# A change to a kernel

A Trainium2 kernel in Tile. Each change is traced through the code before it is run; then its result is given, and at the end why.

## The inputs

From the reference program:

~~~python
kernel_name = 'mk_adj_preln_d4_adj_512_fc15c1'
~~~

The reference program's inputs, by name, type and shape:

~~~text
x: float32 [64, 256, 512]
adj: float32 [64, 256, 256]
L0_gnn_W: float32 [512, 512]
L0_gnn_a: float32 [1024, 1]
L1_gnn_kernel: float32 [512, 512]
L1_gnn_bias: float32 [512]
L2_gnn_kernel: float32 [512, 512]
L3_gnn_W: float32 [512, 1024]
~~~

## The kernel

This version passes the check below.

~~~python
import math
from contextlib import ExitStack
import concourse.bass as bass
import concourse.tile as tile
from concourse import mybir
from concourse._compat import with_exitstack
from concourse.masks import make_identity
F32 = mybir.dt.float32
AF = mybir.ActivationFunctionType
ALU = mybir.AluOpType
AX = mybir.AxisListType
P = 128
EPS_LN = 1e-5
EPS_DEG = 1e-6
ALPHA = 0.2
NEG_INF = -9000000000000000.0
HOP = 0.25
APART = 12.0
STRETCH = 1.1
SPARE = 0.3
A11, A12, A22, S1, S2, S4, S3 = range(7)
B11, B21, B22, T1, T2, T3, T4N = range(7)
class Op:
    def __init__(self, eng, us, fn, tiles, due, urgent):
        self.eng, self.us, self.fn, self.tiles = eng, us, fn, tiles
        self.due, self.urgent = due, urgent
        self.deps, self.heirs = set(), set()
class Plan:
    def __init__(self):
        self.ops, self.writer, self.readers = [], {}, {}
    def add(self, eng, us, fn, reads, writes, tiles, due, urgent):
        if eng not in ("PE", "DMA"):
            us *= STRETCH
        op = Op(eng, us, fn, tiles, due, urgent)
        for k in reads:
            op.deps |= self.writer.get(k, set())
        for k in writes:
            op.deps |= self.writer.get(k, set()) | self.readers.get(k, set())
        for k in reads:
            self.readers.setdefault(k, set()).add(op)
        for k in writes:
            self.writer[k] = {op}
            self.readers[k] = set()
        self.ops.append(op)
        return op
    def place(self, buffers):
        for i, op in enumerate(self.ops):
            op.at, op.waits, op.ready = i, len(op.deps), 0.0
            for d in op.deps:
                d.heirs.add(op)
            for t in op.tiles:
                t.uses += 1
        for op in reversed(self.ops):
            for h in op.heirs:
                op.due = min(op.due, h.due - (HOP if h.eng != op.eng else 0.0))
            op.due -= op.us
        free = {op.eng: 0.0 for op in self.ops}
        waiting = {e: [op for op in self.ops if op.eng == e and not op.waits] for e in free}
        slots = {tag: [0.0] * n for tag, n in buffers.items()}
        def buffers_for(op):
            at, got = 0.0, {}
            for t in op.tiles:
                for t in [t] + t.partners:
                    if t.slot is None and t not in got:
                        held = [k for u, k in got.items() if u.tag == t.tag]
                        best = min(
                            (s, k) for k, s in enumerate(slots[t.tag] + [math.inf])
                            if k not in held
                        )
                        if best[0] == math.inf:
                            return None
                        at, got[t] = max(at, best[0] + HOP), best[1]
            return (at if got else 0.0), got
        for _ in self.ops:
            choice = None
            for eng, ops in waiting.items():
                here = None
                for op in ops:
                    got = buffers_for(op)
                    if got is None:
                        continue
                    ready = max(op.ready, got[0])
                    spare = SPARE if eng == "PE" else 0.0
                    rank = (max(free[eng], ready + spare), not op.urgent, op.due, op.at)
                    if here is None or rank < here[0]:
                        here = (rank, max(free[eng], ready), op, got[1])
                if here and (choice is None or (here[1], here[0]) < (choice[1], choice[0])):
                    choice = here
            assert choice, "no instruction can start"
            _, start, op, got = choice
            waiting[op.eng].remove(op)
            op.start, end = start, start + op.us
            free[op.eng] = start + op.us / 3 if op.eng == "DMA" else end
            for t, k in got.items():
                t.slot = k
                slots[t.tag][k] = math.inf
            for t in op.tiles:
                t.uses -= 1
                t.last = max(t.last, end)
                if not t.uses:
                    slots[t.tag][t.slot] = t.last
            for h in op.heirs:
                h.waits -= 1
                h.ready = max(h.ready, end + (HOP if h.eng != op.eng else 0.0))
                if not h.waits:
                    waiting[h.eng].append(h)
    def emit(self):
        for op in sorted(self.ops, key=lambda op: (op.start, op.at)):
            op.fn()
class Buffered:
    def __init__(self, shape, tag, name):
        self.shape, self.tag, self.name = shape, tag, name
        self.uses, self.slot, self.last, self.tile, self.partners = 0, None, 0.0, None, []
@with_exitstack
def kernel_body(
    ctx: ExitStack,
    tc: tile.TileContext,
    x: bass.AP,
    adj: bass.AP,
    w0: bass.AP,
    a0: bass.AP,
    w1: bass.AP,
    b1: bass.AP,
    w2: bass.AP,
    w3: bass.AP,
    out: bass.AP,
):
    nc = tc.nc
    B, N, F = x.shape
    O = w0.shape[1]
    NC = N // P
    FC = F // P
    FH = FC // 2
    OH = O // 2
    PSUM = bass.MemoryType.PSUM
    assert NC == 2
    const = ctx.enter_context(tc.tile_pool(name="const", bufs=1))
    sb = ctx.enter_context(tc.tile_pool(name="sb", bufs=1))
    ps = ctx.enter_context(tc.tile_pool(name="ps", bufs=1, space=PSUM))
    plan = Plan()
    class Tiles:
        def __init__(self, name, due):
            self.name, self.due, self.tiles = name, due, {}
        def declare(self, name, shape, pool=None, tag=None):
            tag = pool or tag or name
            self.tiles[name] = Buffered(shape, tag, f"{name}_{self.name}")
        def together(self, first, second):
            self.tiles[first].partners.append(self.tiles[second])
        def __getitem__(self, name):
            t = self.tiles[name]
            if t.tile is None:
                t.tile = (ps if t.tag == "ps" else sb).tile(
                    t.shape, F32, tag=f"{t.tag}{t.slot}", bufs=1, name=t.name
                )
            return t.tile
        def op(self, eng, us, fn, reads=(), writes=(), urgent=False):
            if eng == "DMA":
                us = 2.0 + us / 150.0
            named = [k.split(".")[0] for k in list(reads) + list(writes)]
            tiles = [self.tiles[n] for n in dict.fromkeys(named) if n in self.tiles]
            mine = lambda ks: [k if k[0] == "=" else (self.name, k) for k in ks]
            plan.add(eng, us, lambda: fn(self), mine(reads), mine(writes), tiles, self.due, urgent)
    ident = const.tile([P, P], F32, name="ident")
    eye = const.tile([P, NC, N], F32, name="eye")
    minus_half = const.tile([P, NC], F32, name="minus_half")
    bias = const.tile([P, O], F32, name="bias")
    wa = const.tile([P, 2, F], F32, name="wa")
    wb = [const.tile([P, 7, FH, OH], F32, name=f"wb{n}") for n in range(5)]
    def spread(to, col):
        nc.tensor.transpose(to, col.to_broadcast([P, P]), ident)
    def constants():
        op = Tiles("c", 0.0).op
        op("POOL", 0.6, lambda g: make_identity(nc, ident), (), ["=ident"])
        op("POOL", 0.1, lambda g: nc.gpsimd.memset(minus_half, -0.5), (), ["=half"])
        def put_eye(g):
            nc.gpsimd.memset(eye, 0.0)
            for c in range(NC):
                nc.gpsimd.tensor_copy(eye[:, c, c * P : (c + 1) * P], ident)
        op("POOL", 1.1, put_eye, ["=ident"], ["=eye"])
        op("DMA", 256, lambda g: nc.sync.dma_start(
            bias, b1.rearrange("(u o) -> u o", u=1).to_broadcast([P, O])), (), ["=bias"])
    def logit_weights():
        me = Tiles("l", 0.0)
        op, declare = me.op, me.declare
        declare("wa_col", [P, 2, FC])
        for k in range(FC):
            declare(f"w0{k}", [P, O], tag="junk")
            op("DMA", 256, lambda g, k=k: nc.sync.dma_start(
                g[f"w0{k}"], w0[k * P : (k + 1) * P, :]), (), [f"w0{k}"])
        for j in range(2):
            declare(f"a{j}", [P, O], tag="off")
            op("DMA", 256, lambda g, j=j: nc.sync.dma_start(
                g[f"a{j}"],
                a0[j * O : (j + 1) * O, :].rearrange("o u -> u o").to_broadcast([P, O])),
               (), [f"a{j}"])
        for k in range(FC):
            for j in range(2):
                declare(f"junk{j}{k}", [P, O], tag="junk")
                op("DVE", 0.77, lambda g, j=j, k=k: nc.vector.scalar_tensor_tensor(
                    g[f"junk{j}{k}"], g[f"w0{k}"], 1.0, g[f"a{j}"], ALU.mult, ALU.mult,
                    accum_out=g["wa_col"][:, j, k : k + 1]),
                   [f"w0{k}", f"a{j}"], [f"junk{j}{k}", f"wa_col.{j}"])
        for j in range(2):
            declare(f"pw{j}", [P, F], "ps")
            def go(g, j=j):
                for k in range(FC):
                    spread(g[f"pw{j}"][:, k * P : (k + 1) * P], g["wa_col"][:, j, k : k + 1])
            op("PE", 0.6, go, [f"wa_col.{j}", "=ident"], [f"pw{j}"])
            op("ACT", 0.59, lambda g, j=j: nc.scalar.copy(wa[:, j, :], g[f"pw{j}"]),
               [f"pw{j}"], [f"=wa{j}"])
    def weight_sums(op, n, b12):
        w = wb[n]
        key = lambda i: b12 if i is None else f"=wb{n}.{i}"
        part = lambda g, i: g[b12] if i is None else w[:, i]
        for to, i, j in ((T1, None, B11), (T2, B22, T1), (T3, B22, None), (T4N, B21, T2)):
            op("POOL", 1.28, lambda g, to=to, i=i, j=j: nc.gpsimd.tensor_tensor(
                w[:, to], part(g, i), part(g, j), ALU.subtract),
               [key(i), key(j)], [key(to)])
    def weight(n, w):
        me = Tiles(f"w{n}", 0.0)
        me.declare("b12", [P, FH, OH], tag="b12")
        for at, i, j in ((B11, 0, 0), (None, 0, 1), (B22, 1, 1), (B21, 1, 0)):
            block = w[i * FH * P : (i + 1) * FH * P, j * OH : (j + 1) * OH].rearrange(
                "(k p) o -> p k o", p=P
            )
            me.op("DMA", 256, lambda g, at=at, block=block: nc.sync.dma_start(
                g["b12"] if at is None else wb[n][:, at], block),
                  (), ["b12" if at is None else f"=wb{n}.{at}"])
        weight_sums(me.op, n, "b12")
    def last_weight():
        me = Tiles("w3", 0.0)
        op, declare = me.op, me.declare
        for n in range(2):
            declare(f"b12_{n}", [P, FH, OH], tag="b12")
        for c in range(O // P):
            j, o = divmod(c * P, OH)
            declare(f"w3n{c}", [P, 2 * F], tag="h")
            op("DMA", 512, lambda g, c=c: nc.sync.dma_start(
                g[f"w3n{c}"], w3[c * P : (c + 1) * P, :]), (), [f"w3n{c}"])
            for n in range(2):
                for i in range(NC):
                    pw = f"pw{c}{n}{i}"
                    declare(pw, [P, FH, P], "ps")
                    def go(g, c=c, n=n, i=i, pw=pw):
                        for k in range(FH):
                            f0 = n * F + (i * FH + k) * P
                            nc.tensor.transpose(
                                g[pw][:, k], g[f"w3n{c}"][:, f0 : f0 + P], ident
                            )
                    op("PE", 0.23, go, [f"w3n{c}", "=ident"], [pw])
                    at = (B21 if i else B11) if j == 0 else (B22 if i else None)
                    key = f"b12_{n}" if at is None else f"=wb{3 + n}.{at}"
                    op("ACT", 0.38, lambda g, n=n, at=at, o=o, pw=pw: nc.scalar.copy(
                        (g[f"b12_{n}"] if at is None else wb[3 + n][:, at])[:, :, o : o + P],
                        g[pw]), [pw], [key])
        for n in range(2):
            weight_sums(op, 3 + n, f"b12_{n}")
    def quarter(t, i, j):
        return t[:, i, j * OH : (j + 1) * OH]
    def graph(b):
        me = Tiles(str(b), APART * b)
        op, declare, together = me.op, me.declare, me.together
        XS = ["xs.00", "xs.01", "xs.10", "xs.11"]
        declare("xs", [P, NC, F])
        declare("a_nat", [P, NC, N])
        op("DMA", 512, lambda g: nc.sync.dma_start(
            g["xs"], x[b].rearrange("(c p) f -> p c f", p=P)), (), XS)
        op("DMA", 256, lambda g: nc.sync.dma_start(
            g["a_nat"], adj[b].rearrange("(c p) m -> p c m", p=P)), (), ["a_nat"])
        def norm(l, scale=None):
            st, mv, rs, nb, h = (f"{n}{l}" for n in ("stats", "mv", "rstd", "nb", "h"))
            declare(st, [P, NC, 6], tag="stats")
            declare(mv, [P, NC, 2], tag="mv")
            declare(rs, [P, NC], tag="rstd")
            declare(nb, [P, NC], tag="nb")
            declare(h, [P, NC, F], tag="h")
            for c in range(NC):
                op("DVE", 0.69, lambda g, c=c: nc.vector.bn_stats(g[st][:, c, :], g["xs"][:, c, :]),
                   XS[2 * c : 2 * c + 2], [f"{st}.{c}"])
                op("DVE", 0.18, lambda g, c=c: nc.vector.bn_aggr(g[mv][:, c, :], g[st][:, c, :]),
                   [f"{st}.{c}"], [f"{mv}.{c}"])
            op("POOL", 0.31, lambda g: nc.gpsimd.tensor_scalar_add(g[rs], g[mv][:, :, 1], EPS_LN),
               [f"{mv}.0", f"{mv}.1"], [rs])
            op("POOL", 0.72, lambda g: nc.gpsimd.tensor_tensor(g[rs], g[rs], minus_half, ALU.pow),
               [rs, "=half"], [rs])
            if scale is not None:
                op("DVE", 0.2, lambda g: nc.vector.tensor_tensor(g[rs], g[rs], g[scale], ALU.mult),
                   [rs, scale], [rs])
            op("DVE", 0.3, lambda g: nc.vector.scalar_tensor_tensor(
                g[nb], g[mv][:, :, 0], -1.0, g[rs], ALU.mult, ALU.mult),
               [f"{mv}.0", f"{mv}.1", rs], [nb])
            for c in range(NC):
                op("ACT", 0.81, lambda g, c=c: nc.scalar.activation(
                    g[h][:, c, :], g["xs"][:, c, :], AF.Relu, bias=g[nb][:, c : c + 1],
                    scale=g[rs][:, c : c + 1]), XS[2 * c : 2 * c + 2] + [nb, rs], [f"{h}.{c}"])
        def left_sums(lo, hi, xw, tag):
            declare(xw, [P, 7, FH, P], tag=tag)
            put = lambda *n: [f"{xw}.{i}" for i in n]
            op("ACT", 0.59, lambda g: nc.scalar.copy(
                g[xw][:, A12 : A22 + 1].rearrange("p h k n -> p k h n"),
                g[hi].rearrange("p k (h n) -> p k h n", h=NC)), [hi], put(A12, A22), urgent=True)
            op("ACT", 0.38, lambda g: nc.scalar.copy(g[xw][:, A11], g[lo][:, :, :P]),
               [lo], put(A11), urgent=True)
            op("DVE", 0.43, lambda g: nc.vector.tensor_tensor(
                g[xw][:, S1], g[lo][:, :, P:], g[xw][:, A22], ALU.add),
               [lo] + put(A22), put(S1), urgent=True)
            op("DVE", 0.43, lambda g: nc.vector.tensor_tensor(
                g[xw][:, S2], g[xw][:, S1], g[xw][:, A11], ALU.subtract),
               put(S1, A11), put(S2), urgent=True)
            for i, o in ((A22, S3), (A12, S4)):
                op("POOL", 0.85, lambda g, i=i, o=o: nc.gpsimd.tensor_tensor(
                    g[xw][:, o], g[xw][:, i], g[xw][:, S2], ALU.subtract),
                   put(i, S2), put(o), urgent=True)
        def aggregate(h, moving, l):
            for half in range(2):
                pt = f"pt{l}_{half}"
                declare(pt, [P, FH, N], "ps")
                def go(g, half=half, pt=pt):
                    for kk in range(FH):
                        k = half * FH + kk
                        for c in range(NC):
                            nc.tensor.matmul(
                                g[pt][:, kk, :],
                                lhsT=g[h][:, c, k * P : (k + 1) * P],
                                rhs=g[moving][:, c, :],
                                start=(c == 0),
                                stop=(c == NC - 1),
                            )
                op("PE", 1.73, go, [f"{h}.0", f"{h}.1", moving], [pt])
            together(f"pt{l}_0", f"pt{l}_1")
            left_sums(f"pt{l}_0", f"pt{l}_1", f"xw{l}", "xw")
        PLACE = {(0, 0): 0, (0, 1): 1, (1, 1): 2}
        def project(operands, l, keep, keep_us, total, last):
            kept = f"c{l}"
            declare(kept, [P, 3, OH], tag="c")
            for t in "zyv":
                declare(f"p{t}{l}", [P, OH], "ps")
            def product(bank, left, right, start):
                t = f"p{bank}{l}"
                ends = len(operands) * FH - 1
                def go(g):
                    for i, (xw, n_w) in enumerate(operands):
                        for k in range(FH):
                            at = i * FH + k
                            nc.tensor.matmul(
                                g[t],
                                lhsT=g[xw][:, left, k],
                                rhs=wb[n_w][:, right, k],
                                start=start and at == 0,
                                stop=at == ends,
                                skip_group_check=True,
                            )
                op("PE", 0.864 * len(operands), go,
                   [f"{xw}.{left}" for xw, _ in operands] + [f"=wb{n_w}.{right}" for _, n_w in operands]
                   + ([] if start else [t]), [t])
            def snap(bank, i, j):
                eng, fn = keep(i, j)
                at = PLACE[i, j]
                op(eng, keep_us, lambda g: fn(g, g[kept][:, at], g[f"p{bank}{l}"]),
                   [f"p{bank}{l}", "=bias"], [f"{kept}.{i}{j}"], urgent=True)
            def add(bank, i, j):
                at = PLACE[i, j]
                op("DVE", total[0], lambda g: total[1](g, i, g[kept][:, at], g[f"p{bank}{l}"]),
                   [f"p{bank}{l}", f"{kept}.{i}{j}"], [f"{kept}.{i}{j}"], urgent=True)
            product("z", A11, B11, True)
            snap("z", 0, 0)
            product("v", S1, T1, True)
            product("z", S2, T2, False)
            snap("z", 0, 1)
            product("y", A12, B21, True)
            add("y", 0, 0)
            product("z", S3, T3, False)
            snap("z", 1, 1)
            add("v", 1, 1)
            product("z", A22, T4N, False)
            last(f"pz{l}")
            product("v", S4, B22, False)
            add("v", 0, 1)
        def plain_keep(i, j):
            return "ACT", lambda g, to, block: nc.scalar.copy(to, block)
        plain_total = (0.43, lambda g, i, to, block: nc.vector.tensor_tensor(to, block, to, ALU.add))
        def both(t):
            return t[:, 0:2].rearrange("p a o -> p (a o)")
        def pieces(l):
            kept = f"c{l}"
            return (
                (1, "xs.10", lambda g: g[f"pz{l}"], [f"pz{l}"], lambda g: quarter(g["xs"], 1, 0), ["xs.10"], 256),
                (1, "xs.11", lambda g: g[kept][:, 2], [f"{kept}.11"], lambda g: quarter(g["xs"], 1, 1), ["xs.11"], 256),
                (0, "xs.0", lambda g: both(g[kept]), [f"{kept}.00", f"{kept}.01"], lambda g: g["xs"][:, 0, :], ["xs.00", "xs.01"], 512),
            )
        declare("pa", [P, NC, N], "ps")
        def transpose_a(g):
            for m in range(NC):
                for c in range(NC):
                    nc.tensor.transpose(
                        g["pa"][:, m, c * P : (c + 1) * P],
                        g["a_nat"][:, c, m * P : (m + 1) * P], ident
                    )
        op("PE", 0.45, transpose_a, ["a_nat", "=ident"], ["pa"])
        declare("aT", [P, NC, N])
        op("ACT", 0.59, lambda g: nc.scalar.copy(g["aT"], g["pa"]), ["pa"], ["aT"], urgent=True)
        declare("deg", [P, NC])
        declare("dh", [P, NC])
        declare("rdeg", [P, NC])
        norm(0)
        op("DVE", 0.67, lambda g: nc.vector.tensor_reduce(g["deg"], g["a_nat"], AX.X, ALU.add),
           ["a_nat"], ["deg"])
        op("POOL", 0.36, lambda g: nc.gpsimd.tensor_scalar_add(g["dh"], g["deg"], 1.0), ["deg"], ["dh"])
        op("POOL", 0.72, lambda g: nc.gpsimd.tensor_tensor(g["dh"], g["dh"], minus_half, ALU.pow),
           ["dh", "=half"], ["dh"])
        op("DVE", 0.18, lambda g: nc.vector.tensor_scalar_max(g["rdeg"], g["deg"], EPS_DEG),
           ["deg"], ["rdeg"])
        op("DVE", 0.18, lambda g: nc.vector.reciprocal(g["rdeg"], g["rdeg"]), ["rdeg"], ["rdeg"])
        declare("lg", [P, 2, NC])
        for j in range(2):
            for c in range(NC):
                declare(f"junk{j}{c}", [P, F], tag="junk")
                op("DVE", 0.77, lambda g, j=j, c=c: nc.vector.scalar_tensor_tensor(
                    g[f"junk{j}{c}"], g["h0"][:, c, :], 1.0, wa[:, j, :], ALU.mult, ALU.mult,
                    accum_out=g["lg"][:, j, c : c + 1]),
                   [f"h0.{c}", f"=wa{j}"], [f"junk{j}{c}", f"lg.{j}{c}"])
        declare("pl", [P, N], "ps")
        def spread_logits(g):
            for c in range(NC):
                spread(g["pl"][:, c * P : (c + 1) * P], g["lg"][:, 0, c : c + 1])
        op("PE", 0.23, spread_logits, ["lg.00", "lg.01", "=ident"], ["pl"])
        declare("e", [P, NC, N], tag="mva")
        for c in range(NC):
            op("ACT", 0.47, lambda g, c=c: nc.scalar.activation(
                g["e"][:, c, :], g["pl"], AF.Identity, bias=g["lg"][:, 1, c : c + 1]),
               ["pl", f"lg.1{c}"], [f"e.{c}"], urgent=True)
        E = ["e.0", "e.1"]
        declare("off", [P, NC, N])
        op("DVE", 0.48, lambda g: nc.vector.tensor_scalar(
            g["off"], g["aT"], 0.5, NEG_INF, ALU.is_le, ALU.mult), ["aT"], ["off"])
        op("DVE", 0.69, lambda g: nc.vector.scalar_tensor_tensor(
            g["e"], g["e"], ALPHA, g["e"], ALU.mult, ALU.max), E, E)
        op("DVE", 0.69, lambda g: nc.vector.scalar_tensor_tensor(
            g["e"], g["aT"], 0.5, g["e"], ALU.is_gt, ALU.mult), E + ["aT"], E)
        op("DVE", 0.69, lambda g: nc.vector.tensor_tensor(g["e"], g["e"], g["off"], ALU.add),
           E + ["off"], E)
        declare("top", [P, NC])
        op("DVE", 0.68, lambda g: nc.vector.tensor_reduce(g["top"], g["e"], AX.X, ALU.max, negate=True),
           E, ["top"])
        declare("den", [P, NC])
        for c in range(NC):
            op("ACT", 0.69, lambda g, c=c: nc.scalar.activation(
                g["e"][:, c, :], g["e"][:, c, :], AF.Exp, bias=g["top"][:, c : c + 1],
                accum_out=g["den"][:, c : c + 1]), [f"e.{c}", "top"], [f"e.{c}", f"den.{c}"])
        op("DVE", 0.17, lambda g: nc.vector.reciprocal(g["den"], g["den"]),
           ["den.0", "den.1"], ["den.0", "den.1"])
        for c in range(NC):
            op("DVE", 0.37, lambda g, c=c: nc.vector.tensor_scalar_mul(
                g["e"][:, c, :], g["e"][:, c, :], g["den"][:, c : c + 1]),
               [f"e.{c}", f"den.{c}"], [f"e.{c}", "e"])
        aggregate("h0", "e", 0)
        def elu0(i, key, y, y_keys, to, to_keys, n, tag):
            us = 0.42 if n == 256 else 0.61
            ex = f"ex{tag}"
            declare(ex, [P, n], tag=f"ex{n}")
            op("ACT", us, lambda g: nc.scalar.activation(g[ex], y(g), AF.Relu, scale=-1.0),
               y_keys, [ex], urgent="pz0" in y_keys)
            op("ACT", us, lambda g: nc.scalar.activation(g[ex], g[ex], AF.Exp, scale=-1.0), [ex], [ex])
            us = 0.43 if n == 256 else 0.69
            op("DVE", us, lambda g: nc.vector.scalar_tensor_tensor(
                to(g), y(g), 0.0, to(g), ALU.max, ALU.add), y_keys + to_keys, to_keys,
               urgent="pz0" in y_keys)
            op("DVE", us, lambda g: nc.vector.scalar_tensor_tensor(
                to(g), g[ex], -1.0, to(g), ALU.add, ALU.add), [ex] + to_keys, to_keys)
        first, second, third = pieces(0)
        project([("xw0", 0)], 0, plain_keep, 0.38, plain_total, lambda _: elu0(*first, "a"))
        elu0(*second, "b")
        elu0(*third, "c")
        norm(1, "dh")
        declare("ahT", [P, NC, N], tag="mva")
        op("POOL", 1.28, lambda g: nc.gpsimd.tensor_tensor(g["ahT"], g["aT"], eye, ALU.add),
           ["aT", "=eye"], ["ahT"])
        aggregate("h1", "ahT", 1)
        def scaled(g, i, to, block, j):
            nc.vector.scalar_tensor_tensor(
                to, block, g["dh"][:, i : i + 1], bias[:, j * OH : (j + 1) * OH], ALU.mult, ALU.add
            )
        def scaled_keep(i, j):
            return "DVE", lambda g, to, block: scaled(g, i, to, block, j)
        scaled_total = (0.49, lambda g, i, to, block: nc.vector.scalar_tensor_tensor(
            to, block, g["dh"][:, i : i + 1], to, ALU.mult, ALU.add))
        def relu_add(i, key, y, y_keys, to, to_keys, n):
            op("DVE", 0.43 if n == 256 else 0.69, lambda g: nc.vector.scalar_tensor_tensor(
                to(g), y(g), 0.0, to(g), ALU.max, ALU.add), y_keys + to_keys, to_keys,
               urgent="pz3" in y_keys)
        first, second, third = pieces(1)
        def last1(pz):
            declare("v1", [P, OH], tag="ex256")
            op("DVE", 0.49, lambda g: scaled(g, 1, g["v1"], g[pz], 0), [pz, "=bias"], ["v1"], urgent=True)
            relu_add(1, "xs.10", lambda g: g["v1"], ["v1"], first[4], first[5], 256)
        project([("xw1", 1)], 1, scaled_keep, 0.49, scaled_total, last1)
        relu_add(*second)
        relu_add(*third)
        norm(2)
        declare("mask", [P, NC])
        for c in range(NC):
            declare(f"junkm{c}", [P, F], tag="junk")
            op("ACT", 0.91, lambda g, c=c: nc.scalar.activation(
                g[f"junkm{c}"], g["xs"][:, c, :], AF.Abs, bias=g["xs"][:, c, 0:1], scale=-1.0,
                accum_out=g["mask"][:, c : c + 1]),
               XS[2 * c : 2 * c + 2], [f"junkm{c}", f"mask.{c}"])
        op("DVE", 0.17, lambda g: nc.vector.tensor_scalar(g["mask"], g["mask"], 0.0, None, ALU.is_gt),
           ["mask.0", "mask.1"], ["mask.0", "mask.1"])
        aggregate("h2", "aT", 2)
        def masked(i, key, y, y_keys, to, to_keys, n, tag):
            v = f"v2{tag}"
            declare(v, [P, n], tag=f"ex{n}")
            op("ACT", 0.5 if n == 256 else 0.72, lambda g: nc.scalar.activation(
                g[v], y(g), AF.Relu, scale=g["mask"][:, i : i + 1]), y_keys + [f"mask.{i}"], [v],
               urgent="pz2" in y_keys)
            op("DVE", 0.43 if n == 256 else 0.69, lambda g: nc.vector.tensor_tensor(
                to(g), g[v], to(g), ALU.add), [v] + to_keys, to_keys)
        first, second, third = pieces(2)
        project([("xw2", 2)], 2, plain_keep, 0.38, plain_total, lambda _: masked(*first, "a"))
        masked(*second, "b")
        masked(*third, "c")
        norm(3)
        declare("pr", [P, N], "ps")
        def spread_rdeg(g):
            for c in range(NC):
                spread(g["pr"][:, c * P : (c + 1) * P], g["rdeg"][:, c : c + 1])
        op("PE", 0.23, spread_rdeg, ["rdeg", "mv3.0", "=ident"], ["pr"])
        for c in range(NC):
            op("DVE", 0.43, lambda g, c=c: nc.vector.tensor_tensor(
                g["aT"][:, c, :], g["aT"][:, c, :], g["pr"], ALU.mult), ["pr", "aT"],
               ["aT", f"aT3.{c}"], urgent=True)
        for half in range(2):
            ph = f"ph_{half}"
            declare(ph, [P, FH, N], "ps")
            def transpose_h(g, half=half, ph=ph):
                for kk in range(FH):
                    k = half * FH + kk
                    for c in range(NC):
                        nc.tensor.transpose(
                            g[ph][:, kk, c * P : (c + 1) * P],
                            g["h3"][:, c, k * P : (k + 1) * P], ident
                        )
            op("PE", 0.45, transpose_h, ["h3.0", "h3.1", "=ident"], [ph])
        together("ph_0", "ph_1")
        left_sums("ph_0", "ph_1", "hw", "hw")
        aggregate("h3", "aT", 3)
        project([("hw", 3), ("xw3", 4)], 3, plain_keep, 0.38, plain_total,
                lambda _: relu_add(*pieces(3)[0]))
        _, second, third = pieces(3)
        relu_add(*second)
        relu_add(*third)
        op("DMA", 512, lambda g: nc.sync.dma_start(
            out[b].rearrange("(c p) f -> p c f", p=P), g["xs"]), XS, [])
    constants()
    logit_weights()
    weight(0, w0)
    weight(1, w1)
    weight(2, w2)
    last_weight()
    for b in range(B):
        graph(b)
    buffers = dict(
        xs=5, a_nat=2, aT=5, h=5, mva=4, xw=4, hw=1, c=3, off=2, junk=4, b12=1, ex256=3, ex512=2,
        wa_col=1, ps=8,
    )
    for tag in ("stats", "mv", "rstd", "nb", "deg", "dh", "rdeg", "lg", "top", "den", "mask"):
        buffers[tag] = 6
    plan.place(buffers)
    with tc.manual_schedule():
        plan.emit()
_INS = [
    "x", "adj", "L0_gnn_W", "L0_gnn_a", "L1_gnn_kernel", "L1_gnn_bias",
    "L2_gnn_kernel", "L3_gnn_W",
]
_OUTS = [((64, 256, 512), "float32")]
def kernel(**inputs):
    import numpy as _np
    import concourse.bacc as _bacc
    import concourse.tile as _tile
    from concourse import mybir as _mybir
    from concourse.bass_utils import run_bass_kernel_spmd as _run
    nc = _bacc.Bacc("TRN2", target_bir_lowering=False, num_devices=1)
    arrays, args = {}, []
    for name in _INS:
        a = _np.ascontiguousarray(inputs[name])
        arrays[f"in_{name}_dram"] = a
        args.append(nc.dram_tensor(f"in_{name}_dram", a.shape, _mybir.dt.from_np(a.dtype), kind="ExternalInput").ap())
    for i, (shape, dtype) in enumerate(_OUTS):
        dt = _mybir.dt.from_np(_np.dtype(dtype))
        args.append(nc.dram_tensor(f"out_{i}_dram", shape, dt, kind="ExternalOutput").ap())
    with _tile.TileContext(nc) as tc:
        kernel_body(tc, *args)
    r = _run(nc, [arrays], core_ids=[0])
    got = tuple(r.results[0][f"out_{i}_dram"] for i in range(len(_OUTS)))
    return got[0]
~~~

## The check

Each version is built for the chip and then run in the instruction-level simulator with its race detector on. The run must end, and the outputs must be finite and agree with the reference within bounds. A version can fail by a data race, a semaphore race, a deadlock, NaN or inf, wrong values, a read of memory that it has not written, or a refusal by the build. The simulator fills memory that was never written with NaN and refuses most reads of bytes that still belong to an earlier tile. Tile gives a tile its slot at its first write; tiles of one tag take their slots in the order in which the code first writes them, while other ready work may be reordered; a deadlock over slots is found when the kernel is built. The race detector takes semaphore waits and drains, with what follows from them, as order. Queue order serves between TensorE's matmuls and transposes, except in the row-tile case below; on another engine it does not order a compute instruction's write after an earlier compute instruction's read, whatever the distance. It also counts as data races, when nothing orders them, two engines on one PSUM bank and 32-partition quadrant, reads included; two matmuls from different row tiles of one tiling mode into one bank and quadrant; and two Pool instructions in which different Q7 cores both read or both write the same 16 partitions, the cores being counted from each operand's start partition. A wait on an engine's compute instruction covers its earlier compute instructions. Most reads of SBUF or PSUM bytes last written under another tensor's name are refused, padding included.

## Change 1, to the kernel above

~~~diff
--- before.py
+++ after.py
@@ -10,13 +10,14 @@
 ALU = mybir.AluOpType
 AX = mybir.AxisListType
 P = 128
+BANK = 512
 EPS_LN = 1e-5
 EPS_DEG = 1e-6
 ALPHA = 0.2
 NEG_INF = -9000000000000000.0
 HOP = 0.25
-APART = 12.0
-STRETCH = 1.1
+APART = 14.0
+STRETCH = 1.15
 SPARE = 0.3
 A11, A12, A22, S1, S2, S4, S3 = range(7)
 B11, B21, B22, T1, T2, T3, T4N = range(7)
@@ -148,10 +149,14 @@
             self.tiles[first].partners.append(self.tiles[second])
         def __getitem__(self, name):
             t = self.tiles[name]
-            if t.tile is None:
-                t.tile = (ps if t.tag == "ps" else sb).tile(
-                    t.shape, F32, tag=f"{t.tag}{t.slot}", bufs=1, name=t.name
-                )
+            assert t in self.open, f"{name} is not among the keys"
+            if t.tile is None and t.tag == "ps":
+                bank = ps.tile([P, BANK], F32, tag=f"ps{t.slot}", bufs=1, name=t.name)
+                t.tile = bank[:, : math.prod(t.shape[1:])]
+                if len(t.shape) == 3:
+                    t.tile = t.tile.rearrange("p (a b) -> p a b", a=t.shape[1])
+            elif t.tile is None:
+                t.tile = sb.tile(t.shape, F32, tag=f"{t.tag}{t.slot}", bufs=1, name=t.name)
             return t.tile
         def op(self, eng, us, fn, reads=(), writes=(), urgent=False):
             if eng == "DMA":
@@ -159,7 +164,10 @@
             named = [k.split(".")[0] for k in list(reads) + list(writes)]
             tiles = [self.tiles[n] for n in dict.fromkeys(named) if n in self.tiles]
             mine = lambda ks: [k if k[0] == "=" else (self.name, k) for k in ks]
-            plan.add(eng, us, lambda: fn(self), mine(reads), mine(writes), tiles, self.due, urgent)
+            def go():
+                self.open = tiles
+                fn(self)
+            plan.add(eng, us, go, mine(reads), mine(writes), tiles, self.due, urgent)
     ident = const.tile([P, P], F32, name="ident")
     eye = const.tile([P, NC, N], F32, name="eye")
     minus_half = const.tile([P, NC], F32, name="minus_half")
@@ -330,7 +338,7 @@
             together(f"pt{l}_0", f"pt{l}_1")
             left_sums(f"pt{l}_0", f"pt{l}_1", f"xw{l}", "xw")
         PLACE = {(0, 0): 0, (0, 1): 1, (1, 1): 2}
-        def project(operands, l, keep, keep_us, total, last):
+        def project(operands, l, keep, keep_us, total, last, also=[]):
             kept = f"c{l}"
             declare(kept, [P, 3, OH], tag="c")
             for t in "zyv":
@@ -357,11 +365,11 @@
                 eng, fn = keep(i, j)
                 at = PLACE[i, j]
                 op(eng, keep_us, lambda g: fn(g, g[kept][:, at], g[f"p{bank}{l}"]),
-                   [f"p{bank}{l}", "=bias"], [f"{kept}.{i}{j}"], urgent=True)
+                   [f"p{bank}{l}"] + also, [f"{kept}.{i}{j}"], urgent=True)
             def add(bank, i, j):
                 at = PLACE[i, j]
                 op("DVE", total[0], lambda g: total[1](g, i, g[kept][:, at], g[f"p{bank}{l}"]),
-                   [f"p{bank}{l}", f"{kept}.{i}{j}"], [f"{kept}.{i}{j}"], urgent=True)
+                   [f"p{bank}{l}", f"{kept}.{i}{j}"] + also, [f"{kept}.{i}{j}"], urgent=True)
             product("z", A11, B11, True)
             snap("z", 0, 0)
             product("v", S1, T1, True)
@@ -491,9 +499,9 @@
         first, second, third = pieces(1)
         def last1(pz):
             declare("v1", [P, OH], tag="ex256")
-            op("DVE", 0.49, lambda g: scaled(g, 1, g["v1"], g[pz], 0), [pz, "=bias"], ["v1"], urgent=True)
+            op("DVE", 0.49, lambda g: scaled(g, 1, g["v1"], g[pz], 0), [pz, "dh", "=bias"], ["v1"], urgent=True)
             relu_add(1, "xs.10", lambda g: g["v1"], ["v1"], first[4], first[5], 256)
-        project([("xw1", 1)], 1, scaled_keep, 0.49, scaled_total, last1)
+        project([("xw1", 1)], 1, scaled_keep, 0.49, scaled_total, last1, ["dh", "=bias"])
         relu_add(*second)
         relu_add(*third)
         norm(2)
~~~

### Trace

1. Hunks in order.
   - Constants: `BANK = 512` is new; `APART` goes 12.0→14.0 and `STRETCH` 1.1→1.15. These feed only the planner's times.
   - `__getitem__`: asserts that the tile belongs to the running op. PSUM tiles become a `[P, 512]` F32 bank, sliced and perhaps rearranged, under tags `ps0`..`ps7`. SBUF tiles are made as before.
   - `op`: wraps the function in `go`, which sets `self.open = tiles`.
   - `project`: gains `also=[]`; `snap` and `add` append it; the fixed `"=bias"` leaves `snap`.
   - `last1` and the layer-1 `project` call name `"dh"`. This touches tag `dh` (6 slots) and its use count.

2. Does the assertion fire anywhere? `tiles` comes from the part of each key before the dot, kept if declared. `Buffered` defines no `__eq__`, so `in` is by identity. Setup ops:
   - `logit_weights`: the DVE op opens `w0k`, `a{j}`, `junk{j}{k}`, `wa_col`; `spread` uses `pw{j}` and `wa_col`; the copy uses `pw{j}`. All are keyed.
   - `weight`: a block with `at` not None never indexes `g`; the other has key `"b12"`.
   - `weight_sums`: `part(g, None)` is `g[b12]`, and `key(None)` is the same name.
   - `last_weight`: the transpose keys `w3n{c}` and `pw`; the copy indexes `b12_n` only when its key is that name.

   No miss here.

3. Graph ops, layer 0 front.
   - `norm`: stats reads `xs` and writes `st`; aggr has `st` and `mv`; the Pool ops have `mv`, `rs`; the scale op lists `scale`, which is `"dh"`; `nb` has `mv`, `rs`, `nb`; the activation lists `xs`, `nb`, `rs`, `h`.
   - `pa`, `aT`, `deg`, `dh`, `rdeg`: each operand is keyed.
   - Logits: `h0`, `lg`, `junk`; `wa` is a const.
   - Softmax: `e`, `pl`, `lg`, `aT`, `off`, `top`, `den`. The Exp op lists `e.{c}`, `top`, `den.{c}`.
   - `left_sums`: the S1 op lists `lo` and `xw`; the others list `hi` or `lo` with `xw`, or `xw` alone.

   Closed by those key lists.

4. Graph ops, later layers.
   - `product`: `{xw}.{left}` covers both operands in layer 3 (`hw`, `xw3`), and `t` is in the writes.
   - `elu0`, `relu_add`, `masked`: `y_keys` names `pz` or `c{l}`, `to_keys` names `xs`, and `masked` adds `mask.{i}`.
   - `spread_rdeg` has `rdeg` and `pr`. The `aT` scaling keys `aT3.{c}`; `aT3` is undeclared and filtered out, while `aT` is listed.
   - `transpose_h` has `h3` and `ph`. The output DMA lists `XS`.
   - Layer 1: `scaled` reads `g["dh"]`. `snap` now carries `["dh", "=bias"]` through `also`, `add` likewise, and `last1` lists `"dh"`.

   Each of the places where `dh` was a hidden read is exactly where the diff adds it. The assertion holds everywhere.

5. Does dropping `"=bias"` from plain snaps lose an order? `plain_keep` is `nc.scalar.copy(to, block)`, which reads no bias. In layer 1 the snaps get it from `also`. `scaled_total` does not read bias; the extra key is harmless. `bias` is written by its DMA in `constants()`, planned first, so `writer["=bias"]` exists before those reads. The default list is never mutated, being used only in `+ also`.

6. Is the new PSUM view legal and the same shape?
   - `pt0_0`: `[128, 2, 256]`, product 512, slice `[:, :512]`, rearranged with a=2, b=256. `[:, kk, :]` is 256 contiguous columns, 1 KiB.
   - `pw{c}{n}{i}`: `[128, 2, 128]`, 256 columns, a=2, b=128.
   - `pzl`: `[P, 256]`, a plain slice, 1 KiB at the bank's start.
   - `pw{j}`: `[P, 512]`, the whole bank.
   
   The left-sum copy rearranges `p k (h n)` on an access pattern whose last dim is contiguous 256, splitting into 2×128. The matmul outputs keep the same columns as before. Eight tags of 2048 bytes are 16 KiB per partition, the size the Trainium skill's PSUM page gives: 8 banks of 2 KiB. No overflow.

7. Could unwritten columns of the larger tile be read? Readers go through the sliced `t.tile`. `pl` is filled by two 128-column spreads and read as 256; `pr` likewise; `pa` by four transposes into 512 columns. Every sliced column is written before its reader. Columns past the slice are reached by nothing.

8. Does the accumulation in one bank change? `z` starts with `start and at == 0` on the A11 product; later products use `start=False` over the same 256 columns. `y`, `z` and `v` hold different slots while live, so different banks. In `aggregate`, group kk=0 ends before kk=1 starts in the same bank. The second start clears the bank's bits, but nothing adds to kk=0 afterwards. The PSUM page says data is kept when bits are cleared. Sound.

9. Slot life of `dh`. Formerly the count ended with the scale op of `norm(1, "dh")`, while layer 1's totals read on. Now `t.uses` counts the snaps, adds and `last1`, so `slots["dh"][k]` stays infinite until the last of them. Another graph's first write of that slot is then emitted after those reads. This removes a hazard: a reuse first written before a remaining read.

10. Could the longer hold make planning stick at `assert choice`? `xs` allows five graphs past loading; `dh` has six slots. A graph running ahead without `xs` can take `dh`, since `deg` needs only `a_nat`. Suppose graph 5 takes the sixth and graph 6 waits. Graph 6 then holds a `deg` slot, but the five graphs with `xs` need no new `dh` if theirs were taken earlier; `rdeg`, also six slots and held to layer 3, bounded the same run-ahead already. So `dh` is not a tighter limit than `rdeg`.

11. Could the new `APART`/`STRETCH` produce a stuck plan over `ps` or `aT`? A run-ahead `pa` holds a bank until `aT` (five slots) is free. A larger `APART` gives later graphs later due times and so favours older graphs, which reduces that run-ahead. The exact greedy schedule over 64 graphs cannot be formed by hand; this stays a residual risk. If it finishes, `emit` sorts by `start`, and any reuse starts at least `HOP` after the earlier tile's `t.last`, so first writes follow the earlier readers in the emitted order.

12. Ordering at run time: semaphores come from the tile accesses, whose operands and engines are unchanged. PSUM readers are ACT and DVE, never Pool. Adding keys only adds planner edges: `dh` is never rewritten after its two Pool ops, so no cycle arises.

13. Weighing. No certain fault was found. The riskiest new access is `g["dh"]` under the assertion in layer 1, closed by `["dh", "=bias"]` in the `project` call and `[pz, "dh", "=bias"]` in `last1`. The remaining risk is the changed greedy plan getting stuck while building. The forecast is a pass.

Verdict before the run: it passes the check (chance of passing: 85 in 100).

### Result

The version passed the check.

## Why change 1 passed

A near version deadlocked:

~~~text
DeadlockException: Deadlock detected!
Tile dh_10_1696 (needed by I-1697, InstTensorScalarPtr from kernel.py::412) is waiting for a slot of tag 'dh4' of pool 'sb' (bufs=1); all of that tag's slots are held by dh_4_760.
If the tiles on a line above must be live at the same time, raise bufs= for their tag or give some of them another tag.
  line 595, in kernel: with _tile.TileContext(nc) as tc:
~~~

From that version to this one (the hunks that bear on the fault; 2 others are left out):

~~~diff
--- before.py
+++ after.py
@@ -335,5 +339,5 @@
             left_sums(f"pt{l}_0", f"pt{l}_1", f"xw{l}", "xw")
         PLACE = {(0, 0): 0, (0, 1): 1, (1, 1): 2}
-        def project(operands, l, keep, keep_us, total, last):
+        def project(operands, l, keep, keep_us, total, last, also=[]):
             kept = f"c{l}"
             declare(kept, [P, 3, OH], tag="c")
@@ -362,9 +366,9 @@
                 at = PLACE[i, j]
                 op(eng, keep_us, lambda g: fn(g, g[kept][:, at], g[f"p{bank}{l}"]),
-                   [f"p{bank}{l}", "=bias"], [f"{kept}.{i}{j}"], urgent=True)
+                   [f"p{bank}{l}"] + also, [f"{kept}.{i}{j}"], urgent=True)
             def add(bank, i, j):
                 at = PLACE[i, j]
                 op("DVE", total[0], lambda g: total[1](g, i, g[kept][:, at], g[f"p{bank}{l}"]),
-                   [f"p{bank}{l}", f"{kept}.{i}{j}"], [f"{kept}.{i}{j}"], urgent=True)
+                   [f"p{bank}{l}", f"{kept}.{i}{j}"] + also, [f"{kept}.{i}{j}"], urgent=True)
             product("z", A11, B11, True)
             snap("z", 0, 0)
@@ -496,7 +500,7 @@
         def last1(pz):
             declare("v1", [P, OH], tag="ex256")
-            op("DVE", 0.49, lambda g: scaled(g, 1, g["v1"], g[pz], 0), [pz, "=bias"], ["v1"], urgent=True)
+            op("DVE", 0.49, lambda g: scaled(g, 1, g["v1"], g[pz], 0), [pz, "dh", "=bias"], ["v1"], urgent=True)
             relu_add(1, "xs.10", lambda g: g["v1"], ["v1"], first[4], first[5], 256)
-        project([("xw1", 1)], 1, scaled_keep, 0.49, scaled_total, last1)
+        project([("xw1", 1)], 1, scaled_keep, 0.49, scaled_total, last1, ["dh", "=bias"])
         relu_add(*second)
         relu_add(*third)
~~~

The easiest place to break was the life of `dh`. `scaled` and `scaled_total` read `g["dh"][:, i : i + 1]`, but without `"dh"` among the keys the planner counts its last use at the scale op of `norm(1, "dh")`. `place` then frees the slot while layer 1 still has reads to come. A later graph's `dh` can be placed on it, and `emit` may issue that first write before those reads.

The near version shows this. `dh_10_1696` waits for `dh4`, held by `dh_4_760`: graph 10 was given graph 4's slot. The message names the waiting instruction but not the reads; likely they are graph 4's layer-1 reads, issued after I-1697 in the manual order.

Now `["dh", "=bias"]` reaches every layer-1 `snap` and `add` through `also`, and `last1` lists `"dh"`. Each adds to `t.uses`, so the slot stays `math.inf` until the last read, and a reuse starts at least `HOP` later. The rule comes from the code and the message. The assertion only exposes a hidden read; it orders nothing.

The starting kernel had the same hidden reads. No line protected them; its emitted order under `APART = 12.0` and `STRETCH = 1.1` likely never put the reuse first.

On a chip. No chip run of this version is shown, and a pass in the simulator leaves that open.

The trace in hindsight. The forecast was right. Step 9 decided it: the added keys prolong the slot hold, "a reuse first written before a remaining read" being the near version's deadlock.

Step 12 is false in "Adding keys only adds planner edges": a key naming a declared tile also raises `t.uses`, which is the effect that matters here and which step 9 itself states. Step 4 is false in "`y_keys` names `pz` or `c{l}`": the `relu_add` in `last1` passes `["v1"]`, which is declared, so the assertion still holds. Step 1's "These feed only the planner's times" holds for `APART` and `STRETCH` alone: `BANK` sets the shape of the PSUM tiles.

Step 11 left the greedy plan open, since 64 graphs were not formed by hand; the result settles that it completes and that the build finds no slot cycle for this input.

To carry over. When a hand-made planner frees slots from declared keys, check that every tile an op's function indexes, helper functions included, is among its keys, above all when timing constants that reorder the plan change.
